# A change to a kernel

A Trainium2 kernel in Tile for eight cores. Each change is traced through the code before it is run; then its result is given, and at the end why.

## The inputs

From the reference program:

~~~python
kernel_name = 'mk_adj_ffn_d1_adj_r2_c0cf47'
_drawn_inputs = setup_float32
def setup_float32(seed: int=0):
    np.random.seed(seed)
    _w = jnp.asarray
    def _rec_inputs():
        import jax
        import jax.numpy as jnp
        _gk = jax.random.key(0)
        x = 7.22e-05 + 1 * jax.random.normal(jax.random.fold_in(_gk, 1), (64, 128, 512), jnp.float32)
        _a = jax.random.bernoulli(jax.random.fold_in(_gk, 2), 0.125, (64, 128, 128))
        _a = jnp.logical_or(_a, jnp.swapaxes(_a, -1, -2))
        _a = jnp.logical_or(_a, jnp.eye(128, dtype=bool))
        _af = _a.astype(jnp.float32)
        _af = _af * jax.random.uniform(jax.random.fold_in(_gk, 3), (64, 128, 128), jnp.float32, 0.05, 4.42607)
        adj = _af
        return (x, adj)
    x, adj = _rec_inputs()
    def _L0_gnn_setup():
        import jax, jax.numpy as jnp
        import numpy as np
        NUM_HEADS = 16
        key = jax.random.key(0)
        ks = jax.random.split(key, 7)
        B, N, D = (16, 256, 512)
        return {'x': jax.random.normal(ks[0], (B, N, D), dtype=jnp.float32), 'spatial_encoding': jax.random.normal(ks[1], (B, N, N), dtype=jnp.float32), 'edge_encoding': jax.random.normal(ks[2], (B, N, N), dtype=jnp.float32), 'Wq': jax.random.normal(ks[3], (D, D), dtype=jnp.float32) * D ** (-0.5), 'Wk': jax.random.normal(ks[4], (D, D), dtype=jnp.float32) * D ** (-0.5), 'Wv': jax.random.normal(ks[5], (D, D), dtype=jnp.float32) * D ** (-0.5), 'Wo': jax.random.normal(ks[6], (D, D), dtype=jnp.float32) * D ** (-0.5)}
    _L0_gnn_all = _L0_gnn_setup()
    _L0_gnn_in = {k: v for k, v in _L0_gnn_all.items() if k in ('Wq', 'Wk', 'Wv', 'Wo')}
    del _L0_gnn_all
    def _L0_ffn_setup():
        import jax, jax.numpy as jnp
        import numpy as np
        B, S, D, E, K = (4, 1024, 512, 8, 2)
        EPS, W_THRES, TEMP = (0.0001, 0.1, 1.0)
        key = jax.random.key(0)
        k1, k2, k3, k4, k5 = jax.random.split(key, 5)
        x = jax.random.normal(k1, (B, S, D), dtype=jnp.float32)
        gate_W = jax.random.normal(k2, (D, E), dtype=jnp.float32) * 0.02
        gate_b = jnp.zeros((E,), dtype=jnp.float32)
        expert_W = jax.random.normal(k3, (E, D, D), dtype=jnp.float32) * 0.02
        expert_b = jnp.zeros((E, D), dtype=jnp.float32)
        return {'x': x, 'gate_W': gate_W, 'gate_b': gate_b, 'expert_W': expert_W, 'expert_b': expert_b}
    _L0_ffn_all = _L0_ffn_setup()
    _L0_ffn_in = {k: v for k, v in _L0_ffn_all.items() if k in ('gate_W', 'gate_b', 'expert_W', 'expert_b')}
    del _L0_ffn_all
    return {'x': x, 'adj': adj, 'L0_gnn_Wq': _L0_gnn_in['Wq'], 'L0_gnn_Wk': _L0_gnn_in['Wk'], 'L0_gnn_Wv': _L0_gnn_in['Wv'], 'L0_gnn_Wo': _L0_gnn_in['Wo'], 'L0_ffn_gate_W': _L0_ffn_in['gate_W'], 'L0_ffn_gate_b': _L0_ffn_in['gate_b'], 'L0_ffn_expert_W': _L0_ffn_in['expert_W'], 'L0_ffn_expert_b': _L0_ffn_in['expert_b']}
def setup_float32(seed=0):
    import zlib
    import numpy as np
    out = dict(_drawn_inputs(seed))
    spreads = {'L0_ffn_gate_b': (0.0, 0.1), 'L0_ffn_expert_b': (0.0, 0.1)}
    factors = {}
    for name, (base, spread) in spreads.items():
        noise = np.random.default_rng([zlib.crc32(name.encode()), seed]).standard_normal(out[name].shape)
        drawn = base * np.exp(spread * noise) if base else spread * noise
        out[name] = jnp.asarray(drawn.astype(out[name].dtype))
    for name, factor in factors.items():
        out[name] = (out[name] * factor).astype(out[name].dtype)
    return out
def setup_inputs():
    return {k: jnp.asarray(v).astype(jnp.bfloat16) for k, v in setup_float32(0).items()}
~~~

## The kernel

This version passes the check below.

~~~python
from contextlib import nullcontext
import numpy as np
import ml_dtypes
from concourse import mybir
import concourse.bass as bass
from concourse.libnrt import (
    PhysicalAddress,
    get_dma_mask_from_physical,
    logical_to_physical_core_id,
)
BF = mybir.dt.bfloat16
F32 = mybir.dt.float32
U32 = mybir.dt.uint32
ALU = mybir.AluOpType
ACT = mybir.ActivationFunctionType
AX = mybir.AxisListType
ENG = mybir.EngineType
NB = 8
EPS = 1e-4
WTH = 0.1
def input_shard_spec():
    m = ("core_a", "core_b", "hbm")
    return {"x": (m, None, None), "adj": (m, None, None)}
def kernel(tc, ins, outs):
    nc = tc.nc
    out = outs[0]
    x, adj = ins["x"], ins["adj"]
    pid_sp = nc.sync.partition_id()
    is0 = pid_sp == 0
    bf = ml_dtypes.bfloat16
    ident_np = np.eye(128, dtype=np.float32).astype(bf)
    sel_np = np.zeros((128, 4, 128), np.float32)
    for i in range(4):
        for g in range(4):
            sel_np[32 * i + g, g, :] = 1.0
    blk_np = np.zeros((128, 32), np.float32)
    for p in range(128):
        blk_np[p, p % 32] = 2.0
    const_d = nc.inline_tensor(np.concatenate([ident_np, blk_np.astype(bf)], axis=1))
    sel_d = nc.inline_tensor(sel_np.reshape(128, 512).astype(bf))
    selc_np = np.zeros((128, 4, 128), np.float32)
    for i in range(2):
        for q in range(4):
            selc_np[36 * i + q, q, :] = 1.0
    selc_d = nc.inline_tensor(selc_np.reshape(128, 512).astype(bf))
    with (
        tc.tile_pool(name="cst", bufs=1) as cst,
        tc.tile_pool(name="sb", bufs=2) as sb,
        tc.tile_pool(name="small", bufs=2) as sm,
        tc.tile_pool(name="psS", bufs=1, space=bass.MemoryType.PSUM) as psS,
        tc.tile_pool(name="psB", bufs=1, space=bass.MemoryType.PSUM) as psB,
    ):
        const = cst.tile([128, 160], BF, name="const")
        sel_t = cst.tile([128, 512], BF, name="sel")
        xs = [cst.tile([128, 2, 512], BF, name=f"xs{p}") for p in range(4)]
        adjs = cst.tile([128, NB, 128], BF, name="adjs")
        adjR = [cst.tile([128, 4, 4, 128], BF, name=f"adjR{h}") for h in range(2)]
        adjT = [None] * NB
        adjTa = cst.tile([128, 4, 3, 128], BF, name="adjTa")
        adjTb = cst.tile([128, 4, 4, 128], BF, name="adjTb")
        adT = nc.dram_tensor("adT", [128, 896], BF)
        wraw = [cst.tile([128, 4, 512], BF, name=f"wraw{i}") for i in range(4)]
        wT = [cst.tile([128, 4, 512], BF, name=f"wT{i}") for i in range(4)]
        ew = cst.tile([128, 4, 8 * 512], BF, name="ew")
        warm = cst.tile([128, 512], BF, name="warm")
        recv = nc.dram_tensor("recv", [NB + 1, 7, 128, 512], BF)
        ebp = cst.tile([128, 512], BF, name="ebp")
        selc_t = cst.tile([128, 512], BF, name="selc")
        cbp = [cst.tile([128, 4, 32], BF, name=f"cbp{i}") for i in range(2)]
        gw = cst.tile([128, 4, 8], BF, name="gw")
        gb = cst.tile([128, 8], BF, name="gb")
        xnT = [cst.tile([128, 4, 256], BF, name=f"xnT{p}") for p in range(4)]
        QT = [cst.tile([128, 4, 256], BF, name=f"QT{p}") for p in range(4)]
        KT = [cst.tile([128, 4, 256], BF, name=f"KT{p}") for p in range(4)]
        V = [cst.tile([128, 16, 33], BF, name=f"V{b}") for b in range(NB)]
        negm = [cst.tile([128, 4, 32], BF, name=f"negm{i}") for i in range(2)]
        iota8 = cst.tile([128, 8], F32, name="iota8")
        nhalf = cst.tile([128, 2], F32, name="nhalf")
        order = ["B0", "B1", "B2", "B3"]
        held = set()
        def bank(shape=(128, 512), dt=F32, hold=False):
            t = next(q for q in order if q not in held)
            order.remove(t)
            order.append(t)
            if hold:
                held.add(t)
            return psB.tile(list(shape), dt, name=t.lower(), tag=t), t
        def release(t):
            held.discard(t)
            order.remove(t)
            order.append(t)
        ident = const[:, 0:128]
        blk = const[:, 128:160].unsqueeze(1).to_broadcast([128, 4, 32])
        sel = sel_t[:].rearrange("p (g m) -> p g m", g=4)
        selc = selc_t[:].rearrange("p (q m) -> p q m", q=4)
        W = [ins["L0_gnn_Wq"], ins["L0_gnn_Wk"], ins["L0_gnn_Wv"], ins["L0_gnn_Wo"]]
        xr = x.rearrange("(p b) n d -> p n b d", b=2)
        def wload(eng, i):
            eng.dma_start(wraw[i][:], W[i].rearrange("(c p) d -> p c d", p=128))
        nc.vector.memset(warm[:], 0.0)
        nc.gpsimd.memset(nhalf[:], -0.5)
        nc.gpsimd.memset(ebp[64:96, :], 0.0)
        wq = W[0].rearrange("(c p) d -> p c d", p=128)
        nc.sync.dma_start(xs[0][:, 0, :], xr[0][:, 0, :])
        nc.scalar.dma_start(xs[0][:, 1, :], xr[0][:, 1, :])
        nc.sync.dma_start(const[:], const_d[:, :])
        nc.sync.dma_start(wraw[0][:, 2:4, :], wq[:, 2:4, :])
        nc.scalar.dma_start(wraw[0][:, 0:2, :], wq[:, 0:2, :])
        for c in (0, 2):
            nc.sync.dma_start(wraw[1][:, c:c + 2, :],
                              W[1].rearrange("(c p) d -> p c d", p=128)[:, c:c + 2, :])
        nc.sync.dma_start(xs[1][:], xr[1])
        nc.sync.dma_start(adjs[:], adj.rearrange("b n m -> n b m"))
        wload(nc.sync, 2)
        def adj_rows(batches):
            for b in batches:
                for i in range(4):
                    nc.sync.dma_start(
                        adjR[b // 4][32 * i:32 * i + 32, :, b % 4, :],
                        adj[b].rearrange("(j r) m -> r j m", j=4))
        def late_loads():
            adj_rows(range(1, 4))
            nc.sync.dma_start(gw[:], ins["L0_ffn_gate_W"].rearrange("(c p) e -> p c e", p=128))
            nc.sync.dma_start(gb[:], ins["L0_ffn_gate_b"].rearrange("(o e) -> o e", o=1).to_broadcast([128, 8]))
            nc.sync.dma_start(selc_t[:], selc_d[:, :])
            nc.sync.dma_start(ebp[64:72, :], ins["L0_ffn_expert_b"][:, :])
            nc.sync.dma_start(xs[3][:], xr[3])
            for e in range(8):
                nc.sync.dma_start(
                    ew[:, :, e * 512:(e + 1) * 512],
                    ins["L0_ffn_expert_W"][e].rearrange("(c p) f -> p c f", p=128),
                )
            adj_rows(range(4, NB))
        nc.sync.dma_start(sel_t[:], sel_d[:, :])
        adj_rows([0])
        wload(nc.sync, 3)
        nc.sync.dma_start(xs[2][:], xr[2])
        for t in negm:
            nc.vector.memset(t[:], 0.0)
        for t in cbp:
            nc.gpsimd.memset(t[:], 0.0)
        for b in range(NB):
            nc.gpsimd.memset(V[b][:, :, 32:33], 1.0)
        nc.gpsimd.iota(iota8[:], pattern=[[1, 8]], base=0, channel_multiplier=0,
                       allow_small_or_imprecise_dtypes=True)
        with tc.collective(
            replica_groups=[list(range(8))], shared_outs=[recv[:, :, :, :]], sems=NB + 1
        ) as cc:
            def ln_stats(srcs, tag):
                n = len(srcs)
                mv = sm.tile([128, n, 2], F32, name="mv", tag="mv" + tag)
                rs = sm.tile([128, n], F32, name="rs", tag="rs" + tag)
                for q, src in enumerate(srcs):
                    st = sm.tile([128, 6], F32, name="bnst", tag="bnst" + tag)
                    nc.vector.bn_stats(st[:], src)
                    nc.vector.bn_aggr(mv[:, q, :], st[:])
                nc.gpsimd.tensor_scalar(rs[:], mv[:, :, 1], 1e-5, None, op0=ALU.add)
                nc.gpsimd.tensor_tensor(rs[:], rs[:], nhalf[:, 0:n], op=ALU.pow)
                return mv, rs
            def ln_apply(dst, src, mv, rs, q):
                nc.vector.tensor_scalar(
                    dst, src, mv[:, q, 0:1], rs[:, q:q + 1],
                    op0=ALU.subtract, op1=ALU.mult,
                )
            def transpose4(dst, src, dve=False):
                ps = bank([128, 4, 128], BF)[0]
                for k in range(4):
                    nc.tensor.transpose(ps[:, k, :], src[:, k * 128:(k + 1) * 128], ident)
                if dve:
                    nc.vector.tensor_copy(dst, ps)
                else:
                    nc.scalar.copy(dst, ps)
            def wtrans(i, hf, tag, dve):
                ps = mm_tile(tag, [128, 4, 256], BF)
                for c in range(2):
                    for kd in range(4):
                        nc.tensor.transpose(
                            ps[:, kd, c * 128:(c + 1) * 128],
                            wraw[i][:, 2 * hf + c, kd * 128:(kd + 1) * 128], ident,
                        )
                d = wT[i][:, :, hf * 256:(hf + 1) * 256]
                if dve:
                    nc.vector.tensor_copy(d, ps[:])
                else:
                    nc.scalar.copy(d, ps[:])
            def x_t(p, q, xn, tag=None, dve=None):
                ps = mm_tile(tag, [128, 4, 128], BF)
                for k in range(4):
                    nc.tensor.transpose(ps[:, k, :], xn[:, k * 128:(k + 1) * 128], ident)
                evac(xnT[p][:, :, q * 128:(q + 1) * 128], ps[:], dve)
            def ln1_stats(p):
                return ln_stats([xs[p][:, q, :] for q in range(2)], "a")
            def ln1_apply(p, l):
                tr = []
                for q in range(2):
                    xn = sb.tile([128, 512], BF, name="xn", tag="xn", bufs=4)
                    ln_apply(xn[:], xs[p][:, q, :], *l, q)
                    tr.append(lambda q=q, xn=xn: x_t(p, q, xn))
                return tr
            early = [0]
            def mm_tile(tag=None, shape=(128, 512), dt=F32):
                if tag is None:
                    return bank(shape, dt)[0]
                return psS.tile(list(shape), dt, name="mms", tag=tag)
            def evac(d, ps, dve=None, scale=1.0):
                if dve is None:
                    dve = early[0]
                if dve:
                    nc.vector.tensor_scalar(d, ps, scale, None, op0=ALU.mult)
                else:
                    nc.scalar.activation(d, ps, ACT.Copy, scale=scale)
            def proj_qk(p, i, oo, tag=None, dve=None):
                ps = mm_tile(tag)
                for q in range(2):
                    o = 2 * oo + q
                    for k in range(4):
                        nc.tensor.matmul(
                            ps[:, q * 256:(q + 1) * 256],
                            wT[i][:, k, o * 128:(o + 1) * 128],
                            xnT[p][:, k, :], start=(k == 0), stop=(k == 3),
                        )
                d = (QT, KT)[i][p][:, 2 * oo:2 * oo + 2, :]
                pr = ps[:].rearrange("p (q t) -> p q t", q=2)
                evac(d, pr, dve, 512.0 ** -0.5 if i == 0 else 1.0)
            def proj_v(b, tag=None, dve=None):
                ps = mm_tile(tag)
                p, q = divmod(b, 2)
                for k in range(4):
                    nc.tensor.matmul(
                        ps[:], xnT[p][:, k, q * 128:(q + 1) * 128], wT[2][:, k, :],
                        start=(k == 0), stop=(k == 3),
                    )
                evac(V[b][:, :, 0:32], ps[:].rearrange("p (h d) -> p h d", h=16), dve)
            def proj(p):
                r = []
                for i in range(2):
                    for oo in range(2):
                        r.append(lambda i=i, oo=oo: proj_qk(p, i, oo))
                for q in range(2):
                    r.append(lambda q=q: proj_v(2 * p + q))
                return r
            def adj_t(b, tag=None, dve=None):
                ps = mm_tile(tag)
                for j in range(4):
                    for i in range(4):
                        nc.tensor.matmul(
                            ps[32 * i:32 * i + 32, j * 128:(j + 1) * 128],
                            adjs[:, b, 32 * j:32 * j + 32], ident,
                            start=True, stop=True, tile_position=(0, 32 * i),
                            skip_group_check=True,
                        )
                adjT[b] = sb.tile([128, 4, 128], BF, name="adjT", tag="adjT", bufs=1)
                evac(adjT[b][:].rearrange("p j n -> p (j n)"), ps[:], dve)
            def adj_ts():
                ps = mm_tile(None, [128, 7, 128], BF)
                for k in range(7):
                    nc.tensor.transpose(ps[:, k, :], adjs[:, 1 + k, :], ident)
                aT = cst.tile([128, 7, 128], BF, name="aT")
                nc.scalar.copy(aT[:], ps[:])
                nc.sync.dma_start(adT[:, :], aT[:].rearrange("p b n -> p (b n)"))
                for t, b0, nb in ((adjTa, 1, 3), (adjTb, 4, 4)):
                    for i in range(4):
                        nc.sync.dma_start(
                            t[32 * i:32 * i + 32].rearrange("r j b n -> r j (b n)"),
                            adT[:, (b0 - 1) * 128:(b0 + nb - 1) * 128]
                            .rearrange("(j r) x -> r j x", j=4))
                    for k in range(nb):
                        adjT[b0 + k] = t[:, :, k, :]
            def score_mm(T, b, bias, lh, rh, nmT=None):
                p, q = divmod(b, 2)
                ts = slice(q * 128, (q + 1) * 128)
                for j in range(4):
                    for i in range(4):
                        r = slice(32 * i, 32 * i + 32)
                        nc.tensor.matmul(
                            T[i][:, :, 32 * j:32 * j + 32], bias[r, j, :], blk[r],
                            start=(j == 0), stop=True, tile_position=(32 * i, 0),
                            skip_group_check=(j > 0),
                        )
                for g in range(4):
                    for i in range(4):
                        r = slice(32 * i, 32 * i + 32)
                        nc.tensor.matmul(
                            T[i][:, g, :], lh[p][r, g, ts], rh[p][r, g, ts],
                            start=False, stop=True, tile_position=(32 * i, 0),
                            skip_group_check=True,
                        )
                if nmT is not None:
                    for g in range(4):
                        for i in range(4):
                            r = slice(32 * i, 32 * i + 32)
                            nc.tensor.matmul(
                                T[i][:, g, :], sel[r, g, :], nmT[r, :],
                                start=False, stop=True, tile_position=(32 * i, 0),
                                skip_group_check=True,
                            )
            def score_tiles(name):
                return [psS.tile([128, 4, 128], F32, name=f"{name}{i}", tag=f"S{i}")
                        for i in range(4)]
            def scores(b):
                S = score_tiles("S")
                score_mm(S, b, adjT[b], QT, KT)
                for i in range(4):
                    nc.vector.tensor_reduce(
                        negm[b % 2][:, i, 0:4], S[i][:], axis=AX.X, op=ALU.max, negate=True
                    )
            def max_t(b, dve=False):
                ps = bank([128, 128], BF)[0][:]
                nc.tensor.transpose(
                    ps, negm[b % 2][:].rearrange("p a c -> p (a c)"), ident)
                nmT = sb.tile([128, 128], BF, name="nmT", tag="nmT")
                if dve:
                    nc.vector.tensor_copy(nmT[:], ps)
                else:
                    nc.scalar.copy(nmT[:], ps)
                return nmT
            def scores_t(b, nmT):
                ST = score_tiles("ST")
                score_mm(ST, b, adjR[b // 4][:, :, b % 4, :], KT, QT, nmT)
                PT = []
                for i in range(4):
                    t = sb.tile([128, 4, 128], BF, name="PT", tag=f"PT{i}")
                    nc.scalar.activation(t[:], ST[i][:], ACT.Exp)
                    PT.append(t)
                return PT
            def pv(b, PT, hf, oN):
                nm = negm[b % 2]
                o = bank([128, 2, 4, 33])[0]
                for ii in range(2):
                    for g in range(4):
                        h = 4 * g + 2 * hf + ii
                        nc.tensor.matmul(
                            o[:, ii, g, :], PT[2 * hf + ii][:, g, :], V[b][:, h, :],
                            start=True, stop=True,
                        )
                with tc.high_priority(offset=400):
                    rr = sm.tile([128, 2, 4], F32, name="rr", tag="rr")
                    mk = sm.tile([128, 2, 4], F32, name="mk", tag="mk")
                    nc.vector.reciprocal(rr[:], o[:, :, :, 32])
                    nc.vector.scalar_tensor_tensor(
                        mk[:], o[:, :, :, 32], 128.0, nm[:, 2 * hf:2 * hf + 2, 0:4],
                        op0=ALU.not_equal, op1=ALU.logical_or,
                    )
                    nc.vector.tensor_tensor(rr[:], rr[:], mk[:], op=ALU.mult)
                    nc.vector.tensor_tensor(
                        oN[:, :, 2 * hf:2 * hf + 2, :].rearrange("p g i d -> p i g d"),
                        o[:, :, :, 0:32],
                        rr[:].unsqueeze(3).to_broadcast([128, 2, 4, 32]), op=ALU.mult,
                    )
            def out_proj(b, oT):
                ps = mm_tile()
                for k in range(4):
                    nc.tensor.matmul(ps[:], oT[:, k, :], wT[3][:, k, :],
                                     start=(k == 0), stop=(k == 3))
                with tc.high_priority(offset=400):
                    x2 = sb.tile([128, 512], BF, name="x2", tag="x2", bufs=4)
                    nc.vector.tensor_tensor(x2[:], ps[:], xs[b // 2][:, b % 2, :], op=ALU.add)
                    mv, rs = ln_stats([x2[:]], "b")
                    x2n = sb.tile([128, 512], BF, name="x2n", tag="x2n")
                    ln_apply(x2n[:], x2[:], mv, rs, 0)
                return x2, x2n
            def gate_mm(x2T):
                gp = mm_tile(None, [128, 8])[:]
                for k in range(4):
                    nc.tensor.matmul(gp, x2T[:, k, :], gw[:, k, :],
                                     start=(k == 0), stop=(k == 3))
                return gp
            def gate(b, gp):
                s = sm.tile([128, 8], F32, name="s", tag="s")
                nc.vector.tensor_tensor(s[:], gp, gb[:], op=ALU.add)
                nc.vector.tensor_scalar(s[:], s[:], EPS, None, op0=ALU.max)
                t8 = sm.tile([128, 8], F32, name="t8", tag="t8")
                i8 = sm.tile([128, 8], U32, name="i8", tag="i8")
                nc.vector.max(t8[:], s[:])
                d8 = sm.tile([128, 8], F32, name="d8", tag="d8")
                nc.vector.tensor_scalar(d8[:], t8[:], t8[:, 0:1], None, op0=ALU.subtract)
                e8 = sm.tile([128, 8], F32, name="e8", tag="e8")
                es = sm.tile([128, 1], F32, name="es", tag="es")
                nc.scalar.activation(e8[:], d8[:], ACT.Exp, accum_out=es[:])
                nc.vector.max_index(i8[:], t8[:], s[:])
                oh = sm.tile([128, 2, 8], F32, name="oh", tag="oh")
                nc.vector.tensor_tensor(
                    oh[:], iota8[:].unsqueeze(1).to_broadcast([128, 2, 8]),
                    i8[:, 0:2].unsqueeze(2).to_broadcast([128, 2, 8]), op=ALU.is_equal)
                ri = sm.tile([128, 1], F32, name="ri", tag="ri")
                nc.vector.reciprocal(ri[:], es[:])
                w2 = sm.tile([128, 2], F32, name="w2", tag="w2")
                wt = sm.tile([128, 1], F32, name="wt", tag="wt")
                nc.vector.tensor_scalar(w2[:], e8[:, 0:2], ri[:], WTH, op0=ALU.mult, op1=ALU.max)
                nc.vector.scalar_tensor_tensor(
                    wt[:], w2[:, 0:1], w2[:, 1:2], w2[:, 0:1], op0=ALU.add, op1=ALU.bypass)
                rt = sm.tile([128, 1], F32, name="rt", tag="rt")
                nc.vector.reciprocal(rt[:], wt[:])
                nc.vector.tensor_scalar(w2[:], w2[:], rt[:], 0.5, op0=ALU.mult, op1=ALU.mult)
                c1 = sm.tile([128, 8], F32, name="c1", tag="c1")
                nc.vector.tensor_scalar(c1[:], oh[:, 0, :], w2[:, 0:1], None, op0=ALU.mult)
                cb = cbp[b % 2]
                nc.vector.scalar_tensor_tensor(
                    cb[:, 0:3, 0:8], oh[:, 1:2, :].to_broadcast([128, 3, 8]), w2[:, 1:2],
                    c1[:].unsqueeze(1).to_broadcast([128, 3, 8]), op0=ALU.mult, op1=ALU.add)
                return cb
            def comb_t(cb):
                ct = bank([128, 128], BF)[0][:]
                nc.tensor.transpose(ct, cb[:].rearrange("p i e -> p (i e)"), ident)
                cT = sb.tile([128, 128], BF, name="cT", tag="cT")
                nc.scalar.copy(cT[:], ct)
                return cT
            def comb_scale(b, cT, x2T):
                last = b == NB - 1
                sums = [bank(hold=True) for _ in range(2 if last else 1)]
                for h, (ps, _) in enumerate(sums):
                    c = slice(256 * h, 256 * h + 256) if last else slice(0, 512)
                    nc.tensor.matmul(ps[:, c], cT[64:96, :], ebp[64:96, c],
                                     start=True, stop=False, tile_position=(64, 0))
                pb = [mm_tile(f"S{h}" if last or b < 2 else None) for h in range(2)]
                for q in range(4):
                    for h in range(2):
                        r = slice(32 * h, 32 * h + 32)
                        nc.tensor.matmul(
                            pb[h][:, q * 128:(q + 1) * 128], selc[r, q, :], cT[r, :],
                            start=True, stop=True, tile_position=(32 * h, 0),
                            skip_group_check=True)
                xe = []
                for h in range(2):
                    cB = sb.tile([128, 4, 128], BF, name="cB", tag="cB")
                    nc.scalar.copy(cB[:].rearrange("p e n -> p (e n)"), pb[h][:])
                    for q in range(2):
                        t = sb.tile([128, 2, 4, 128], BF, name="xe", tag=f"xe{h}{q}")
                        nc.vector.tensor_tensor(
                            t[:], x2T[:].unsqueeze(1).to_broadcast([128, 2, 4, 128]),
                            cB[:, 2 * q:2 * q + 2].unsqueeze(2).to_broadcast([128, 2, 4, 128]),
                            op=ALU.mult)
                        xe.append(t)
                return sums, xe
            def ffn(b, x2, sums, xe):
                def piece(e, c0, c1):
                    cols = slice(c0, c1)
                    ps, held_bank = sums[1 if c0 else 0]
                    for k in range(4):
                        nc.tensor.matmul(
                            ps[:, cols], xe[e // 2][:, e % 2, k, :],
                            ew[:, k, e * 512 + c0:e * 512 + c1],
                            start=False, stop=(e == 7 and k == 3))
                    if e == 7:
                        ot = sb.tile([128, 512], BF, name="ot", tag="ot", bufs=4)
                        with tc.high_priority(offset=400):
                            nc.vector.tensor_tensor(
                                ot[:, cols], ps[:, cols], x2[:, cols], op=ALU.add)
                        nc.sync.dma_start(out[b][:, cols], ot[:, cols])
                        release(held_bank)
                        send(b, ot, c0, c1)
                if b < NB - 1:
                    return [lambda e=e: piece(e, 0, 512) for e in range(8)]
                r = [lambda e=e: piece(e, 0, 256) for e in range(8)]
                r += [lambda e=e: piece(e, 256, 512) for e in range(8)]
                return r
            def slot(b, c0):
                return b + (1 if c0 else 0)
            def rank0_store(b, c0, c1):
                nc.sync.dma_start(
                    out.rearrange("(r b) n d -> b r n d", r=8)[b, 1:8, :, c0:c1],
                    recv[slot(b, c0)][:, :, c0:c1], cond=is0, cond_hint=True,
                )
            pend = []
            def send(b, ot, c0=0, c1=512):
                take = pend.pop(0) if pend else None
                for arm in tc.SwitchCoreId([ENG.Pool], n=256):
                    r = arm.logical % 8
                    base = arm.logical - r
                    node = arm.node_id_4 & 1
                    dst = logical_to_physical_core_id(base, node, trn_type="TRN2")
                    if r == 0:
                        if take is not None:
                            if not st.get("met"):
                                cc.wait_entry_barrier(synchronizes=[recv[:, :, :, :]])
                            tot = 0
                            for q in range(1, 8):
                                src = logical_to_physical_core_id(
                                    base + q, node, trn_type="TRN2")
                                tot += bin(get_dma_mask_from_physical(src, dst)).count("1")
                            cc.wait_inc(cc.sems[slot(take[0], take[1])], tot,
                                        acquire=[recv[slot(take[0], take[1])]])
                    elif ot is not None:
                        me = arm.pa.phys
                        pa = PhysicalAddress.from_phys(dst)
                        cc.remote_dma(
                            recv[slot(b, c0), r - 1][:, c0:c1], ot[:, c0:c1],
                            remote_sem=cc.sems[slot(b, c0)],
                            pid=pa.pnc, routing_id=pa.rid,
                            dma_engine_mask=get_dma_mask_from_physical(me, dst),
                        )
                if take is not None:
                    st["met"] = True
                    rank0_store(*take[:3])
                if ot is not None:
                    pend.append((b, c0, c1, st["n"]))
            st = {"n": 0}
            fill = []
            pre = []
            lag = [3]
            def F(n):
                for _ in range(n):
                    if len(fill) > lag[0]:
                        fill.pop(0)()
                        st["n"] += 0.5 if lag[0] == 0 else 1
                        if pend and st["n"] >= pend[0][3] + 3:
                            send(NB, None)
            def need(b):
                while pre and pre[0][0] <= b:
                    pre.pop(0)[1]()
            def add_pre(p, tr):
                pr = proj(p)
                if p == 1:
                    wo = [(lambda h=h: wtrans(3, h, None, h == 0)) for h in range(2)]
                    e = tr + wo + pr
                elif p == 2:
                    pre[-1:-1] = [(2 * p - 2, tr[1])]
                    pre[-3:-3] = [(2 * p - 2, tr[0])]
                    e = pr
                else:
                    pre[-1:-1] = [(2 * p - 2, t) for t in tr]
                    e = pr
                pre.extend((2 * p, f) for f in e)
            prev = None
            def gate_stage(prev, x2T):
                gp = gate_mm(x2T)
                return gate(prev[0], gp)
            def comb_part(prev, x2T, cT):
                sums, xe = comb_scale(prev[0], cT, x2T)
                fill.extend(ffn(prev[0], prev[1], sums, xe))
            def Q(n):
                for _ in range(n):
                    if pre:
                        pre.pop(0)[1]()
            with tc.manual_schedule(engines={ENG.PE}):
                wps = mm_tile("S3")
                for k in range(8):
                    nc.tensor.matmul(wps[:], warm[:, 0:128], warm[:], start=True, stop=True)
                with tc.manual_schedule(engines={ENG.DVE, ENG.Activation, ENG.Pool, ENG.SP}):
                    xn0 = []
                    lst = [ln_stats([xs[0][:, q, :]], "a") for q in range(2)]
                    for q in range(2):
                        xn = sb.tile([128, 512], BF, name="xn", tag="xn", bufs=4)
                        ln_apply(xn[:], xs[0][:, q, :], *lst[q], 0)
                        xn0.append(xn)
                    wtrans(0, 0, "S0", False)
                    x_t(0, 0, xn0[0], "S1", True)
                    wtrans(0, 1, "S2", False)
                    x_t(0, 1, xn0[1], "S3", True)
                    wtrans(1, 0, None, False)
                    proj_qk(0, 0, 0, "S1", dve=False)
                    wtrans(1, 1, None, True)
                    proj_qk(0, 0, 1, "S3", dve=True)
                    adj_t(0, None, True)
                    proj_qk(0, 1, 0, "S0", dve=False)
                    wtrans(2, 0, None, False)
                    l1 = ln_stats([xs[1][:, q, :] for q in range(2)], "a")
                    proj_qk(0, 1, 1, None, dve=True)
                    wtrans(2, 1, None, False)
                    scores(0)
                    tr1 = []
                    for q in range(2):
                        xn = sb.tile([128, 512], BF, name="xn", tag="xn", bufs=4)
                        ln_apply(xn[:], xs[1][:, q, :], *l1, q)
                        tr1.append(lambda q=q, xn=xn: x_t(1, q, xn))
                    adj_ts()
                    proj_v(0, None, False)
                    proj_v(1, None, False)
                    nmT = max_t(0, True)
                late_loads()
                add_pre(1, tr1)
                q0 = {0: (0, 4, 1, 1, 1, 1, 0, 0, 4), 1: (1, 2, 1, 1, 2, 1, 1, 0, 1),
                      2: (1, 0, 0, 0, 0, 0, 1, 0, 0), 3: (0, 0, 0, 1, 0, 0, 0, 0, 0)}
                for b in range(NB):
                    with (tc.manual_schedule(engines={ENG.DVE}) if b < 1 else nullcontext()):
                        qs = q0.get(b, (0,) * 9)
                        PT = scores_t(b, nmT)
                        early[0] = 1
                        Q(qs[0])
                        F(1)
                        if prev is not None:
                            x2T = sb.tile([128, 4, 128], BF, name="x2T", tag="x2T")
                            transpose4(x2T[:], prev[2], True)
                        F(1)
                        Q(qs[1])
                        early[0] = 0
                        if prev is not None:
                            g = gate_stage(prev, x2T)
                        Q(qs[2])
                        if b < 2:
                            l = ln1_stats(2 + b)
                        oN = sb.tile([128, 4, 4, 32], BF, name="oN", tag="oN")
                        pv(b, PT, 0, oN)
                        F(1)
                        Q(qs[3])
                        pv(b, PT, 1, oN)
                        if b < 2:
                            add_pre(2 + b, ln1_apply(2 + b, l))
                        if b + 1 < NB:
                            need(b + 1)
                            scores(b + 1)
                        F(1)
                        Q(qs[4])
                        oT = sb.tile([128, 4, 128], BF, name="oT", tag="oT")
                        transpose4(oT[:], oN[:].rearrange("p g i d -> p (g i d)"))
                        F(1)
                        Q(qs[5])
                        x2, x2n = out_proj(b, oT)
                        if prev is not None:
                            cT = comb_t(g)
                        F(1)
                        Q(qs[6])
                        if prev is not None:
                            comb_part(prev, x2T, cT)
                        F(1 if b > 1 else 0)
                        Q(qs[7])
                        if b + 1 < NB:
                            nmT = max_t(b + 1)
                        F(1 if b > 1 else 0)
                        Q(qs[8])
                    prev = (b, x2, x2n)
                x2T = sb.tile([128, 4, 128], BF, name="x2T", tag="x2T")
                lag[0] = 0
                F(2)
                transpose4(x2T[:], prev[2], True)
                F(1)
                g = gate_stage(prev, x2T)
                F(3)
                cT = comb_t(g)
                F(1)
                comb_part(prev, x2T, cT)
                F(len(fill))
            send(NB, None)
~~~

## The check

Each version is built for the chip and then run in the instruction-level simulator with its race detector on. The run must end, and the outputs must be finite and agree with the reference within bounds. A version can fail by a data race, a semaphore race, a deadlock, NaN or inf, wrong values, a read of memory that it has not written, or a refusal by the build. The simulator fills memory that was never written with NaN and refuses most reads of bytes that still belong to an earlier tile. Tile gives a tile its slot at its first write; tiles of one tag take their slots in the order in which the code first writes them, while other ready work may be reordered; a deadlock over slots is found when the kernel is built.

## Change 1, to the kernel above

~~~diff
--- before.py
+++ after.py
@@ -16,6 +16,10 @@
 AX = mybir.AxisListType
 ENG = mybir.EngineType
 NB = 8
+I32 = mybir.dt.int32
+G0, GN = 1, 4
+CAP = 4
+FIT = 2
 EPS = 1e-4
 WTH = 0.1
 def input_shard_spec():
@@ -43,6 +47,13 @@
         for q in range(4):
             selc_np[36 * i + q, q, :] = 1.0
     selc_d = nc.inline_tensor(selc_np.reshape(128, 512).astype(bf))
+    tri_d = nc.inline_tensor(np.concatenate(
+        [np.triu(np.ones((128, 128), np.float32), 1), np.ones((128, 128), np.float32)],
+        axis=1).astype(bf))
+    cf_d = nc.inline_tensor(
+        np.tile((128.0 * CAP * np.arange(8)).astype(np.float32), (128, 1)))
+    xd = nc.dram_tensor("xd", [8 * CAP * 128, 512], BF)
+    yd = nc.dram_tensor("yd", [8 * CAP * 128, 512], BF)
     with (
         tc.tile_pool(name="cst", bufs=1) as cst,
         tc.tile_pool(name="sb", bufs=2) as sb,
@@ -63,6 +74,13 @@
         wT = [cst.tile([128, 4, 512], BF, name=f"wT{i}") for i in range(4)]
         ew = cst.tile([128, 4, 8 * 512], BF, name="ew")
         warm = cst.tile([128, 512], BF, name="warm")
+        tri = cst.tile([128, 256], BF, name="tri")
+        reg0 = cst.tile([128, 8], F32, name="reg0")
+        cum = [cst.tile([128, 8], BF, name=f"cum{i}") for i in range(GN)]
+        w2s = cst.tile([128, GN, 2], F32, name="w2s")
+        pos = cst.tile([128, GN, 2], U32, name="pos")
+        flag = cst.tile([128, 1], I32, name="flag")
+        xb = [cst.tile([128, 512], F32, name=f"xb{i}") for i in range(GN)]
         recv = nc.dram_tensor("recv", [NB + 1, 7, 128, 512], BF)
         ebp = cst.tile([128, 512], BF, name="ebp")
         selc_t = cst.tile([128, 512], BF, name="selc")
@@ -125,11 +143,17 @@
             nc.sync.dma_start(selc_t[:], selc_d[:, :])
             nc.sync.dma_start(ebp[64:72, :], ins["L0_ffn_expert_b"][:, :])
             nc.sync.dma_start(xs[3][:], xr[3])
+            nc.sync.dma_start(tri[:], tri_d[:, :])
+            nc.sync.dma_start(reg0[:], cf_d[:, :])
             for e in range(8):
                 nc.sync.dma_start(
                     ew[:, :, e * 512:(e + 1) * 512],
                     ins["L0_ffn_expert_W"][e].rearrange("(c p) f -> p c f", p=128),
                 )
+            for h in range(2):
+                nc.sync.dma_start(
+                    xd.rearrange("(h a p) d -> h p a d", h=2, p=128)[h],
+                    warm[:].unsqueeze(1).to_broadcast([128, 4 * CAP, 512]))
             adj_rows(range(4, NB))
         nc.sync.dma_start(sel_t[:], sel_d[:, :])
         adj_rows([0])
@@ -398,7 +422,127 @@
                 nc.vector.scalar_tensor_tensor(
                     cb[:, 0:3, 0:8], oh[:, 1:2, :].to_broadcast([128, 3, 8]), w2[:, 1:2],
                     c1[:].unsqueeze(1).to_broadcast([128, 3, 8]), op0=ALU.mult, op1=ALU.add)
-                return cb
+                return cb, oh, w2
+            scat = []
+            def route(b, cb, oh, w2, x2n, x2, cT):
+                i = b - G0
+                ohs = sm.tile([128, 8], BF, name="ohs", tag="ohs")
+                nc.vector.tensor_tensor(ohs[:], oh[:, 0, :], oh[:, 1, :], op=ALU.add)
+                nc.gpsimd.tensor_copy(w2s[:, i], w2[:])
+                pp = mm_tile(None, [128, 8])[:]
+                nc.tensor.matmul(pp, tri[:, 0:128], ohs[:], start=True, stop=(i == 0))
+                if i > 0:
+                    nc.tensor.matmul(pp, tri[:, 128:256], cum[i - 1][:], start=False, stop=True)
+                    nc.vector.tensor_tensor(cum[i][:], cum[i - 1][:], ohs[:], op=ALU.add)
+                else:
+                    nc.vector.tensor_copy(cum[i][:], ohs[:])
+                pf = sm.tile([128, 8], F32, name="pf", tag="pf")
+                nc.vector.tensor_tensor(pf[:], pp, reg0[:], op=ALU.add)
+                pm = sm.tile([128, 2, 8], F32, name="pm", tag="pm")
+                nc.vector.tensor_tensor(
+                    pm[:], oh[:], pf[:].unsqueeze(1).to_broadcast([128, 2, 8]), op=ALU.mult)
+                pk = sm.tile([128, 2], F32, name="pk", tag="pk")
+                nc.vector.tensor_reduce(pk[:], pm[:], axis=AX.X, op=ALU.add)
+                nc.vector.tensor_copy(pos[:, i, :], pk[:])
+                for j in range(2):
+                    d = nc.gpsimd.indirect_dma_start(
+                        out=xd[:, :],
+                        out_offset=bass.IndirectOffsetOnAxis(ap=pos[:, i, j:j + 1], axis=0),
+                        in_=x2n[:], in_offset=None,
+                    )
+                    for q in scat:
+                        tc.declare_no_dep(d.ins, q.ins, reason="distinct rows")
+                    scat.append(d)
+                ps = bank()[0]
+                nc.tensor.matmul(ps[:], cT[64:96, :], ebp[64:96, :],
+                                 start=True, stop=True, tile_position=(64, 0))
+                nc.vector.tensor_tensor(xb[i][:], ps[:], x2[:], op=ALU.add)
+            def spill_flag():
+                tot = mm_tile(None, [128, 8])[:]
+                nc.tensor.matmul(tot, tri[:, 128:256], cum[GN - 1][:], start=True, stop=True)
+                mx = sm.tile([128, 1], F32, name="mx", tag="mx")
+                nc.vector.tensor_reduce(mx[:], tot, axis=AX.X, op=ALU.max)
+                nc.vector.tensor_scalar(flag[:], mx[:], 128.0 * FIT, None, op0=ALU.is_gt)
+            xdr = xd.rearrange("(e c p) d -> p e c d", c=CAP, p=128)
+            ydr = yd.rearrange("(e c p) d -> p e c d", c=CAP, p=128)
+            def tile_load(e, c, tag="xg", bufs=6):
+                g = sb.tile([128, 512], BF, name="xg", tag=tag, bufs=bufs)
+                d = nc.sync.dma_start(g[:], xdr[:, e, c, :])
+                for q in scat:
+                    tc.add_manual_dep(
+                        d.ins, q.ins.name,
+                        mybir.DependencyInfo(mybir.DependencyClass.Sync,
+                                             mybir.DependencyReason.DATA),
+                        reason="rows placed")
+                return g
+            def tile_tr(g):
+                t = sb.tile([128, 4, 128], BF, name="xgT", tag="xgT", bufs=3)
+                transpose4(t[:], g)
+                return t
+            def tile_mm(e, c, gT):
+                ps = bank()[0]
+                for k in range(4):
+                    nc.tensor.matmul(ps[:], gT[:, k, :], ew[:, k, e * 512:(e + 1) * 512],
+                                     start=(k == 0), stop=(k == 3))
+                y = sb.tile([128, 512], BF, name="y", tag="y", bufs=4)
+                nc.scalar.copy(y[:], ps[:])
+                nc.sync.dma_start(ydr[:, e, c, :], y[:])
+            def spill():
+                r = nc.values_load(flag[0:1, 0:1], min_val=0, max_val=1,
+                                   engines=[ENG.PE, ENG.Activation, ENG.SP])
+                t0, t1 = [t for t in order if t not in held][:2]
+                with tc.If(r > 0):
+                    for e in range(8):
+                        for c in range(FIT, CAP):
+                            g = tile_load(e, c, "xn", 4)
+                            pt = psB.tile([128, 4, 128], BF, name="pt", tag=t0)
+                            for k in range(4):
+                                nc.tensor.transpose(
+                                    pt[:, k, :], g[:, k * 128:(k + 1) * 128], ident)
+                            gT = sb.tile([128, 4, 128], BF, name="gT", tag="adjT", bufs=1)
+                            nc.scalar.copy(gT[:], pt[:])
+                            ps = psB.tile([128, 512], F32, name="py", tag=t1)
+                            for k in range(4):
+                                nc.tensor.matmul(
+                                    ps[:], gT[:, k, :], ew[:, k, e * 512:(e + 1) * 512],
+                                    start=(k == 0), stop=(k == 3))
+                            y = sb.tile([128, 512], BF, name="ys", tag="xn", bufs=4)
+                            nc.scalar.copy(y[:], ps[:])
+                            nc.sync.dma_start(ydr[:, e, c, :], y[:])
+            def tile_pieces():
+                T = [(e, c) for e in range(8) for c in range(FIT)]
+                g, gT = {}, {}
+                def piece(n):
+                    if n == 0:
+                        for m in range(4):
+                            g[m] = tile_load(*T[m])
+                        gT[0] = tile_tr(g[0])
+                    if n + 4 < len(T):
+                        g[n + 4] = tile_load(*T[n + 4])
+                    if n + 1 < len(T):
+                        gT[n + 1] = tile_tr(g[n + 1])
+                    tile_mm(*T[n], gT[n])
+                r = [lambda n=n: piece(n) for n in range(len(T))]
+                r.insert(8, spill)
+                return r
+            def collect(b):
+                i = b - G0
+                g = []
+                for j in range(2):
+                    t = sb.tile([128, 512], BF, name="yg", tag=f"yg{j}", bufs=2)
+                    nc.gpsimd.indirect_dma_start(
+                        out=t[:], out_offset=None, in_=yd[:, :],
+                        in_offset=bass.IndirectOffsetOnAxis(ap=pos[:, i, j:j + 1], axis=0),
+                    )
+                    g.append(t)
+                xf = sb.tile([128, 512], F32, name="xf", tag="xf", bufs=1)
+                nc.vector.scalar_tensor_tensor(
+                    xf[:], g[0][:], w2s[:, i, 0:1], xb[i][:], op0=ALU.mult, op1=ALU.add)
+                ot = sb.tile([128, 512], BF, name="ot", tag="ot", bufs=4)
+                nc.vector.scalar_tensor_tensor(
+                    ot[:], g[1][:], w2s[:, i, 1:2], xf[:], op0=ALU.mult, op1=ALU.add)
+                nc.sync.dma_start(out[b], ot[:])
+                send(b, ot)
             def comb_t(cb):
                 ct = bank([128, 128], BF)[0][:]
                 nc.tensor.transpose(ct, cb[:].rearrange("p i e -> p (i e)"), ident)
@@ -525,7 +669,15 @@
             def gate_stage(prev, x2T):
                 gp = gate_mm(x2T)
                 return gate(prev[0], gp)
-            def comb_part(prev, x2T, cT):
+            def comb_part(prev, x2T, cT, g):
+                b = prev[0]
+                if G0 <= b < G0 + GN:
+                    route(b, *g, prev[2], prev[1], cT)
+                    if b == G0 + GN - 1:
+                        spill_flag()
+                        fill.extend(tile_pieces())
+                        fill.extend((lambda q=q: collect(q)) for q in range(G0, G0 + GN))
+                    return
                 sums, xe = comb_scale(prev[0], cT, x2T)
                 fill.extend(ffn(prev[0], prev[1], sums, xe))
             def Q(n):
@@ -607,11 +759,11 @@
                         Q(qs[5])
                         x2, x2n = out_proj(b, oT)
                         if prev is not None:
-                            cT = comb_t(g)
+                            cT = comb_t(g[0])
                         F(1)
                         Q(qs[6])
                         if prev is not None:
-                            comb_part(prev, x2T, cT)
+                            comb_part(prev, x2T, cT, g)
                         F(1 if b > 1 else 0)
                         Q(qs[7])
                         if b + 1 < NB:
@@ -626,8 +778,8 @@
                 F(1)
                 g = gate_stage(prev, x2T)
                 F(3)
-                cT = comb_t(g)
+                cT = comb_t(g[0])
                 F(1)
-                comb_part(prev, x2T, cT)
+                comb_part(prev, x2T, cT, g)
                 F(len(fill))
             send(NB, None)
~~~

### Trace

1. The diff, in order.
 - Constants: `G0, GN = 1, 4`, `CAP = 4`, `FIT = 2`; DRAM `tri_d`, `cf_d`, `xd`, `yd` (4096 rows of 512 each).
 - `cst` tiles: `tri`, `reg0`, `cum`, `w2s`, `pos`, `flag`, `xb`.
 - `late_loads`: loads of `tri` and `reg0`, and a zero fill of `xd` from `warm`.
 - `gate` returns `cb, oh, w2`.
 - New functions: `route`, `spill_flag`, `tile_load`, `tile_tr`, `tile_mm`, `spill`, `tile_pieces`, `collect`. New `sb` tags are xg (6), xgT (3), y (4), yg0/yg1 (2 each), xf (1); tags xn, adjT and ot are shared with existing users.
 - `comb_part` routes batches 1 to 4 and returns without `ffn`; the tile pieces and collects join `fill` only at batch 4. The callers pass `g[0]` and `g`.

2. SBUF space, per partition, with small tiles padded to 32 bytes.
 - Old `cst` (including `aT`, 1792) is 131,552. The new `cst` tiles add 512+32+128+32+32+32+8192 = 8960, giving 140,512.
 - Old `sb` is 49,152: xn 4096, adjT 1024, nmT 512, PT 8192, oN 2048, oT 2048, x2 4096, x2n 2048, x2T 2048, cT 512, cB 2048, xe 16,384, ot 4096. New is 6144+3072+4096+4096+2048 = 19,456.
 - `small`: 1344 old and 384 new.
 - Total 210,848. The Trainium skill's SBUF page gives about 208 KiB usable, 212,992 bytes. It fits by about 2 KB.

3. Are the scattered rows in bounds and distinct? `pos` is 512*e plus the strict prefix count inside the batch (`tri[:, 0:128]`, upper triangular with offset 1) plus the column sums of `cum[i-1]` (the ones block). Four batches hold 512 tokens, so an expert sees at most 512 rows, and 512*7+511 = 4095 is the last row of `xd`. Each token picks two different experts, so all rows differ. `declare_no_dep` therefore skips only writes to disjoint rows.

4. Are unfilled rows read as NaN? `xd` is written whole by the zero fill: h of 2, a of 16, p of 128 make 4096 rows. Its source `warm` is memset to 0 at the start. Rows of `yd` for c in 2..3 are written only under `tc.If(r > 0)`, but `collect` reads such a row only where an expert's count exceeds 256, which is exactly when `flag` is 1. Closed by `128.0 * FIT` with `is_gt`.

5. Operands. `route` reads `pp` from PSUM as the only PSUM input beside `reg0` in SBUF. The GpSimd copy of `w2` touches SBUF only. `cT[64:96]` and `ebp[64:96]` start in the same row group with `tile_position=(64, 0)`. The `bn`, gate and combine code is unchanged. No illegal memory shows here.

6. How long does batch 0's FFN now stay open? `F` pops only under `if len(fill) > lag[0]` with `lag = [3]`. Batch 0 is not routed (0 < G0), so iteration b=1 puts its 8 pieces in `fill`; both later `F` calls there have count 0.
 - Iteration 2: eight `F(1)` calls pop while the length exceeds 3, so e=0..4 go and e=5,6,7 remain. `comb_part` for batch 1 routes and returns, adding nothing.
 - Iterations 3 and 4: the length is 3, `3 > 3` is false, and nothing pops. Batches 2 and 3 route.
 - Iteration 5: every `F` before `comb_part` sees length 3. Then batch 4 adds 17 pieces and 4 collects, and the last two `F(1)` pop e=5 and e=6.
 - Iteration 6: the first `F(1)` pops e=7.
 Before the change each iteration added 8 more pieces, so batch 0's last piece left during iteration 3.

7. What does that open FFN hold? One held bank: `bank` skips held tags, so three remain and rotation continues. The `xe` tiles have no new writer until batch 5's `comb_scale` in iteration 6, with two bufs per tag. The remaining one is `x2`: piece e=7 reads `x2[:, cols]` of batch 0.

8. Does `x2` have enough slots? `x2 = sb.tile([128, 512], BF, name="x2", tag="x2", bufs=4)` in `out_proj`, one per batch.
 - b=0..3 take the four slots.
 - b=4's tile, first written in iteration 4 by `nc.vector.tensor_tensor(x2[:], ps[:], xs[b // 2]...)`, needs the slot of batch 0.
 - Batch 0's tile is freed only after its last reader, the add in piece e=7, which is coded in iteration 6.
 So the first write of `x2` for batch 4 must wait for piece e=7 of batch 0.

9. Can piece e=7 run early? Its add needs the matmuls of e=5, 6 and 7 into the held bank. Those are PE instructions, and the whole loop lies under `tc.manual_schedule(engines={ENG.PE})`, so the PE keeps code order. Ahead of them in iteration 5 stands `transpose4(x2T[:], prev[2], True)` with `prev` = batch 4. It reads `x2n` of batch 4, made by `ln_apply(x2n[:], x2[:], ...)` from the `x2` that has no slot. Freedom of the DVE to reorder after b=0 does not help, since the block is PE order.
 The ring: x2(4) write → x2n(4) → PE transposes of iteration 5 → PE matmuls e=5..7 of batch 0 → DVE add → release of x2(0) → x2(4) write. `tc.high_priority` alters priority, not this dependence.

10. Could another trip free x2(0) sooner? `lag[0] = 0` is set only after the loop. `send` does not pop `fill`. `need` and `Q` pop `pre`, not `fill`. None does.

11. Remaining places. `spill` takes tags t0, t1 from banks not held, and its adjT slot was last used by batch 0's scores. `collect` and `tile_mm` order through `yd`, a tracked DRAM tensor. `tile_load` adds Sync dependencies on every scatter. The semaphore slots still belong to one batch each, so a waited total matches one sender set. No earlier fault appears.

12. Weighing: spaces, row bounds and the zero fill close. The ring of step 9 rests on fixed constants (lag 3, `bufs=4`, four routed batches) and on the PE's manual order, so it holds on every schedule. The forecast is a deadlock over the `x2` slots, which should be found while the kernel is being built.

Verdict before the run: it deadlocks (chance of passing: 4 in 100).

### Result

The version passed the check.

## Why change 1 passed

A near version deadlocked:

~~~text
concourse.bass_interp.DeadlockException: Deadlock detected!
Tile xg_2815 (needed by I-2814, BassTileConditionalBlock from kernel.py::493) is waiting for a slot of tag 'xg' (without tag= or offset=, a tile's tag is its name) of pool 'sb' (bufs=6); only 3 of that tag's slots are held (by xg_2680, xg_2701, xg_2778), but this control-flow block can't start until as many are free as its body uses.
If the tiles on a line above must be live at the same time, raise bufs= for their tag or give some of them another tag.
Core 0, ins I-3088, InstMatmult from kernel.py::389 deadlocked waiting for instruction I-2814, BassTileConditionalBlock from kernel.py::493 to start in instruction I-3088
[cut]
~~~

From that version to this one:

~~~diff
--- before.py
+++ after.py
@@ -466,6 +466,6 @@
             xdr = xd.rearrange("(e c p) d -> p e c d", c=CAP, p=128)
             ydr = yd.rearrange("(e c p) d -> p e c d", c=CAP, p=128)
-            def tile_load(e, c):
-                g = sb.tile([128, 512], BF, name="xg", tag="xg", bufs=6)
+            def tile_load(e, c, tag="xg", bufs=6):
+                g = sb.tile([128, 512], BF, name="xg", tag=tag, bufs=bufs)
                 d = nc.sync.dma_start(g[:], xdr[:, e, c, :])
                 for q in scat:
@@ -491,8 +491,23 @@
                 r = nc.values_load(flag[0:1, 0:1], min_val=0, max_val=1,
                                    engines=[ENG.PE, ENG.Activation, ENG.SP])
+                t0, t1 = [t for t in order if t not in held][:2]
                 with tc.If(r > 0):
                     for e in range(8):
                         for c in range(FIT, CAP):
-                            tile_mm(e, c, tile_tr(tile_load(e, c)))
+                            g = tile_load(e, c, "xn", 4)
+                            pt = psB.tile([128, 4, 128], BF, name="pt", tag=t0)
+                            for k in range(4):
+                                nc.tensor.transpose(
+                                    pt[:, k, :], g[:, k * 128:(k + 1) * 128], ident)
+                            gT = sb.tile([128, 4, 128], BF, name="gT", tag="adjT", bufs=1)
+                            nc.scalar.copy(gT[:], pt[:])
+                            ps = psB.tile([128, 512], F32, name="py", tag=t1)
+                            for k in range(4):
+                                nc.tensor.matmul(
+                                    ps[:], gT[:, k, :], ew[:, k, e * 512:(e + 1) * 512],
+                                    start=(k == 0), stop=(k == 3))
+                            y = sb.tile([128, 512], BF, name="ys", tag="xn", bufs=4)
+                            nc.scalar.copy(y[:], ps[:])
+                            nc.sync.dma_start(ydr[:, e, c, :], y[:])
             def tile_pieces():
                 T = [(e, c) for e in range(8) for c in range(FIT)]
~~~

The easiest place to break is `spill`, the one `tc.If` block. Rule, as the message puts it for `xg`: this block can't start until as many of that tag's slots are free as its body uses.

In the near version its body called `tile_load(e, c)` 16 times, so it wanted more `xg` slots than the three left free. `spill` sits at `r.insert(8, spill)`. Pieces 0 to 7 have by then loaded tiles up to 11 and transposed up to tile 8, so tiles 9, 10 and 11 stay live: the three held slots reported. Their transposes come after the block in the PE's manual order, so they could never be freed.

Now `tile_load(e, c, "xn", 4)`, `tag="adjT"` and banks `t0, t1` replace them. The last `xn` readers are the `x_t` transposes of the first iterations, and `adjT` was read only by `scores(0)`. `t0, t1` skip `held`, which contains batch 5's open sum.

The `x2` slots close as well. Slots come from the free pool, not in a ring. `nc.vector.tensor_tensor(xb[i][:], ps[:], x2[:], op=ALU.add)` is the last reader of a routed `x2`, so batches 1 and 2 free their slots in iterations 2 and 3, before batch 4 writes its own.

On a chip. No chip run of this version is shown, and a pass in the simulator leaves that open.

The trace in hindsight. Step 8 went wrong: "b=4's tile ... needs the slot of batch 0". It assumed that four `bufs` rotate by age. Any freed slot serves, and `route` reads `x2` for the last time in its `xb` add. When batch 4's `out_proj` runs, only batches 0 and 3 still hold `x2`, so two of the four slots are free. Listing the last reader of each of the four tiles would have shown this.

Steps 6 and 10 count the open FFN correctly, but step 9's ring and the verdict in step 12 fall with step 8.

Step 11 passed over `spill`, naming `t0`, `t1` and `adjT` without asking about `xn`, or what a conditional block needs free before it starts.

To carry over. When some tiles of a tag stay live long, find the last reader of every tile of that tag before claiming a slot cycle, because any freed slot serves the next first write. For a conditional block, count the slots of each tag its body uses against those held by tiles whose readers come after it.
